# A change to a kernel

A Trainium2 kernel in Tile for eight cores. Each change is traced through the code before it is run; then its result is given, and at the end why.

## The inputs

From the reference program:

~~~python
kernel_name = 'mk_prb_d1_jaxref_r4_a7467f'
~~~

The reference program's inputs, by name, type and shape, before any split over the cores:

~~~text
L0_attn_x: bfloat16 [4, 1024, 512]
L0_attn_qkv_w: bfloat16 [1536, 512]
L0_attn_qkv_norm_w: bfloat16 [512]
L0_attn_proj_w: bfloat16 [512, 512]
L0_attn_proj_norm_w: bfloat16 [512]
L0_attn_norm_w: bfloat16 [512]
L0_attn_s: bfloat16 [16]
L0_ffn_w_gate: bfloat16 [2048, 512]
L0_ffn_w_up: bfloat16 [2048, 512]
L0_ffn_w_down: bfloat16 [512, 2048]
~~~

## The kernel

This version passes the check below.

~~~python
from concourse import mybir
import concourse.bass as bass
from concourse.libnrt import PhysicalAddress
from concourse.replica_groups import (
    get_dma_mask_from_physical,
    logical_to_physical_core_id,
)
BF = mybir.dt.bfloat16
F32 = mybir.dt.float32
ACT = mybir.ActivationFunctionType
ALU = mybir.AluOpType
AX = mybir.AxisListType
G8 = [list(range(8))]
ALL = ("core_a", "core_b", "hbm")
EPS = 1.1920928955078125e-07
def input_shard_spec():
    return {
        "L0_attn_x": (("core_a", "core_b"), "hbm", None),
        "L0_attn_qkv_w": (("core_a", "core_b"), "hbm"),
        "L0_attn_proj_w": (ALL, None),
        "L0_attn_qkv_norm_w": ("hbm",),
        "L0_ffn_w_gate": (ALL, None),
        "L0_ffn_w_up": (ALL, None),
        "L0_ffn_w_down": (None, ALL),
    }
def kernel(tc, ins, outs):
    with (
        tc.sbuf_pool(name="sb", bufs=1) as sb,
        tc.sbuf_pool(name="wk", bufs=3) as wk,
        tc.psum_pool(name="ps", bufs=1) as ps,
        tc.manual_schedule(),
    ):
        _body(tc, ins, outs, sb, wk, ps)
def _body(tc, ins, outs, sb, wk, ps):
    nc = tc.nc
    x = ins["L0_attn_x"]
    out = outs[0]
    wg, wu, wd = ins["L0_ffn_w_gate"], ins["L0_ffn_w_up"], ins["L0_ffn_w_down"]
    wq, wp = ins["L0_attn_qkv_w"], ins["L0_attn_proj_w"]
    s_in = ins["L0_attn_s"]
    PE, V, S, P = nc.tensor, nc.vector, nc.scalar, nc.gpsimd
    def T(shape, dt, name, tag=None):
        return sb.tile(shape, dt, name=name, tag=tag or name)
    def MM(dt=F32, n=512):
        return ps.tile([128, n], dt, name="mm", tag="mm", bufs=4)
    def SC(dt=F32):
        return ps.tile([128, 512], dt, name="sc", tag="sc", bufs=4)
    g_nat = [T([128, 512], BF, f"g_nat{j}", f"qT{j}") for j in range(2)]
    u_nat = T([128, 512], BF, "u_nat", "qT2")
    u_blk = T([128, 4, 2, 64], BF, "u_blk", "qT3")
    a_all = T([128, 1024], BF, "a_all", "y10")
    p_blk = T([128, 2, 4, 32], BF, "p_blk")
    d_blk = T([128, 16, 64], BF, "d_blk", "y11")
    wg2, wu2 = (w.rearrange("(p j) c -> j p c", j=2) for w in (wg, wu))
    x_sb = [T([128, 512], BF, f"x_sb{t}") for t in range(4)]
    def load_x(eng, t):
        eng.dma_start(out=x_sb[t][:], in_=x[0, t * 128:(t + 1) * 128, :])
    load_x(nc.sync, 0)
    nc.scalar.dma_start(out=g_nat[0][:], in_=wg2[0])
    load_x(nc.sync, 1)
    load_x(nc.scalar, 2)
    load_x(nc.sync, 3)
    nc.sync.dma_start(out=u_nat[:], in_=wu2[0])
    nc.sync.dma_start(out=g_nat[1][:], in_=wg2[1])
    s_bc = T([128, 16], BF, "s_bc")
    s_pg = T([128, 4], BF, "s_pg")
    qnw = T([128, 2], BF, "qnw")
    nwp = T([128, 2, 4], BF, "nwp")
    def late_loads():
        qs = wq.rearrange("(m j) (b f) -> b j m f", j=32, b=4)
        for b in range(4):
            nc.sync.dma_start(out=a_all[32 * b:32 * b + 32, 0:768].rearrange("p (m f) -> p m f", m=12), in_=qs[b])
        nc.sync.dma_start(out=a_all[:, 768:], in_=wp[:, :].flatten().rearrange("(p f) -> p f", p=128))
        nc.sync.dma_start(out=qnw[:], in_=ins["L0_attn_qkv_norm_w"][:].rearrange("(p k) -> p k", p=128))
        nc.sync.dma_start(out=s_bc[:], in_=s_in[:].unsqueeze(0).broadcast_to([128, 16]))
        for i in range(4):
            src = s_in[:].rearrange("(g i) -> i g", i=4)[i:i + 1, :].broadcast_to([32, 4])
            nc.sync.dma_start(out=s_pg[32 * i:32 * i + 32, :], in_=src)
        for w, name in enumerate(("L0_attn_norm_w", "L0_attn_proj_norm_w")):
            nw = ins[name][:].rearrange("(g i e) -> g e i", g=4, i=4)
            for g in range(4):
                nc.sync.dma_start(out=nwp[32 * g:32 * g + 32, w], in_=nw[g])
        us = wu2[1].rearrange("(a j) (h b f) -> b h j a f", a=4, h=2, b=4)
        ds = wd.rearrange("(m j) (b f) -> b j m f", j=32, b=4)
        for b in range(4):
            for h in range(2):
                nc.sync.dma_start(out=u_blk[32 * b:32 * b + 32, :, h], in_=us[b, h])
        ps = wp.rearrange("(m j) (b f) -> b j m f", j=32, b=4)
        for b in range(4):
            for m in range(2):
                nc.sync.dma_start(out=p_blk[32 * b:32 * b + 32, m].rearrange("p k i -> p (k i)"), in_=ps[b][:, m])
        for b in range(4):
            nc.sync.dma_start(out=d_blk[32 * b:32 * b + 32], in_=ds[b])
    GW = [T([128, 8, 512], BF, f"GW{j}") for j in range(2)]
    UW = [T([128, 8, 512], BF, f"UW{j}") for j in range(2)]
    AW = T([128, 8, 2, 384], BF, "AW")
    PW = T([128, 8, 4, 64], BF, "PW")
    DW = T([128, 8, 2, 512], BF, "DW")
    ST = T([128, 8, 2], F32, "ST")
    FG = T([128, 9, 128], BF, "FG")
    O = [T([128, 8, 512], BF, f"O{t}") for t in range(4)]
    ident = T([128, 128], BF, "ident")
    ones = T([128, 128], BF, "ones")
    V.memset(ones[:], 1.0)
    P.affine_select(ident[:], ones[:], [[-1, 128]], ALU.is_equal, 0.0, base=0, channel_multiplier=1)
    warm = T([128, 512], BF, "warm")
    V.memset(warm[:], 0.0)
    wact = T([128, 1], F32, "wact")
    S.activation(wact[:], ones[:, 0:1], ACT.Sqrt)
    epsv = T([128, 1], F32, "epsv")
    V.memset(epsv[:], 1e-5)
    nhalf = T([128, 4], F32, "nhalf")
    V.memset(nhalf[:], -0.5)
    V.memset(FG[:, 0], 0.0)
    Sl = T([128, 4, 4, 32], F32, "Sl")
    Sin = T([128, 4, 32], F32, "Sin")
    pid = V.partition_id()
    slot = V.snap((pid & 1) * pid)
    coll = tc.collective(
        replica_groups=G8,
        shared_outs=[b[:] for b in (*GW, *UW, AW, PW, DW, ST, FG)],
        sems=9,
    )
    cc = coll.__enter__()
    sem = cc.sems
    def gather(dst, src, k):
        inc = cc.remote_dma_broadcast_einops(dst, src, remote_sem=sem[k], repeat="R p f -> S p R f")
        return k, inc, dst
    def arrived(h):
        k, inc, dst = h
        cc.wait_inc(sem[k], inc, acquire=[dst])
    def both(h1, h2, *dst):
        assert h1[0] == h2[0]
        cc.wait_inc(sem[h1[0]], h1[1] + h2[1], acquire=list(dst))
    def trans(blocks, pt):
        for i, b in enumerate(blocks):
            PE.transpose(pt[:, i * 128:(i + 1) * 128], b, ident[:])
        return pt
    def ktiles(t):
        v = t[:].rearrange("p (h i k) -> p h k i", h=2, k=2)
        return [v[:, k // 2, k % 2] for k in range(4)]
    gT = [T([128, 512], BF, f"gT{j}") for j in range(2)]
    uT = [T([128, 512], BF, f"uT{j}", f"uT{j}") for j in range(2)]
    dT = T([128, 2, 512], BF, "dT")
    xT = T([128, 4, 512], BF, "xT")
    mv = T([128, 4, 2], F32, "mv")
    std = T([128, 4], F32, "std")
    rstd = T([128, 4], F32, "rstd")
    xn = [T([128, 512], BF, f"xn{t}", f"v2{t}") for t in range(4)]
    def warmup(n):
        p = MM()
        for _ in range(n):
            PE.matmul(p[:, 0:256], warm[:, 0:128], warm[:, 0:256], start=True, stop=True)
    def bn(t):
        bs = wk.tile([128, 6], F32, name="bs", tag="bs", bufs=4)
        V.bn_stats(bs[:], x_sb[t][:])
        return bs
    def stdv(lo, hi):
        S.activation(std[:, lo:hi], mv[:, lo:hi, 1], ACT.Sqrt, bias=epsv[:, 0:1])
    def recip(lo, hi):
        V.reciprocal(rstd[:, lo:hi], std[:, lo:hi])
    def xnorm(t):
        V.tensor_scalar(xn[t][:], x_sb[t][:], mv[:, t, 0:1], rstd[:, t:t + 1], ALU.subtract, ALU.mult)
    def xevac(eng, t, pt):
        eng(xT[:, :, t * 128:(t + 1) * 128], pt[:].rearrange("p (k c) -> p k c", k=4))
    warmup(8)
    b0 = bn(0)
    V.bn_aggr(mv[:, 0], b0[:])
    pga = trans(ktiles(g_nat[0])[0:2], SC(BF))
    S.copy(gT[0][:, 0:256], pga[:, 0:256])
    stdv(0, 1)
    pgb = trans(ktiles(g_nat[0])[2:4], SC(BF))
    S.copy(gT[0][:, 256:512], pgb[:, 0:256])
    S.copy(a_all[0:1, 0:1], ones[0:1, 0:1])
    late_loads()
    warmup(5)
    hG0a = gather(GW[0][:, :, 0:256], gT[0][:, 0:256], 0)
    hG0b = gather(GW[0][:, :, 256:512], gT[0][:, 256:512], 1)
    b1 = bn(1)
    recip(0, 1)
    V.bn_aggr(mv[:, 1], b1[:])
    stdv(1, 2)
    sq = T([128, 512], BF, "sq", "vN3")
    ssq = T([128, 1], F32, "ssq")
    S.activation(sq[:], x_sb[3][:], ACT.Copy, scale=1.0 / 512, accum_out=mv[:, 3, 0:1])
    S.activation(sq[:], x_sb[3][:], ACT.Square, scale=-1.0, bias=mv[:, 3, 0:1], accum_out=ssq[:])
    xnorm(0)
    px0 = trans(ktiles(xn[0]), SC(BF))
    recip(1, 2)
    xnorm(1)
    xevac(V.tensor_copy, 0, px0)
    xevac(S.copy, 1, trans(ktiles(xn[1]), SC(BF)))
    pu0 = trans(ktiles(u_nat), SC(BF))
    pg1 = trans(ktiles(g_nat[1]), SC(BF))
    b2 = bn(2)
    V.tensor_scalar(mv[:, 3, 1:2], ssq[:], 1.0 / 512, None, ALU.mult)
    V.bn_aggr(mv[:, 2], b2[:])
    stdv(2, 4)
    V.tensor_copy(uT[0][:], pu0[:])
    S.copy(gT[1][:], pg1[:])
    S.activation(wact[:], ones[:, 0:1], ACT.Silu)
    recip(2, 4)
    xnorm(2)
    xnorm(3)
    sil = [[None] * 8 for j in range(2)]
    gu = [[T([128, 512], BF, f"gu{j}_{r}") for r in range(8)] for j in range(2)]
    def gate_mm(j, r, p, lo, hi, ks=range(4), first=True):
        for k in ks:
            PE.matmul(p[:, lo:hi], GW[j][:, r, k * 128:(k + 1) * 128], xT[:, k, lo:hi], start=first and k == 0, stop=k == 3)
    def gate_silu(j, r, p):
        sil[j][r] = wk.tile([128, 512], BF, name="sil", tag="sil", bufs=9)
        S.activation(sil[j][r][:], p[:], ACT.Silu)
    def gate(j, r):
        p = MM()
        gate_mm(j, r, p, 0, 512)
        gate_silu(j, r, p)
    def up_mm(j, r, p):
        for k in range(4):
            PE.matmul(p[:], UW[j][:, r, k * 128:(k + 1) * 128], xT[:, k], start=k == 0, stop=k == 3)
    def up(j, r, p=None):
        if p is None:
            p = SC() if j and r < 4 else MM()
            up_mm(j, r, p)
        V.tensor_tensor(gu[j][r][:], p[:], sil[j][r][:], ALU.mult)
    arrived(hG0a)
    arrived(hG0b)
    pgs = [MM() for _ in range(4)] + [SC() for _ in range(2)]
    for r in range(6):
        gate_mm(0, r, pgs[r], 0, 128, (0, 1))
    for r in range(6):
        gate_mm(0, r, pgs[r], 128, 256, (0, 1), False)
    gate_mm(0, 0, pgs[0], 0, 256, (2, 3))
    xevac(V.tensor_copy, 2, trans(ktiles(xn[2]), SC(BF)))
    gate_mm(0, 1, pgs[1], 0, 256, (2, 3))
    xevac(V.tensor_copy, 3, trans(ktiles(xn[3]), SC(BF)))
    gate_mm(0, 2, pgs[2], 0, 256, (2, 3))
    gate_mm(0, 3, pgs[3], 0, 256, (2, 3))
    gate_mm(0, 4, pgs[4], 0, 256, (2, 3))
    gate_mm(0, 5, pgs[5], 0, 256, (2, 3))
    asum = T([128, 2], F32, "asum")
    V.tensor_reduce(asum[:, 0:1], a_all[:, 0:768], AX.X, ALU.add, apply_absolute_value=True)
    V.tensor_reduce(asum[:, 1:2], a_all[:, 768:], AX.X, ALU.add, apply_absolute_value=True)
    hST = gather(ST[:], asum[:], 3)
    hU0 = gather(UW[0][:], uT[0][:], 2)
    hG1 = gather(GW[1][:], gT[1][:], 4)
    for r in range(6):
        gate_mm(0, r, pgs[r], 256, 512)
        gate_silu(0, r, pgs[r])
    rt = T([128, 4], F32, "rt")
    r2 = T([128, 4], F32, "r2")
    tmp4 = T([128, 4], F32, "tmp4")
    V.tensor_tensor(tmp4[:], rstd[:], rstd[:], ALU.mult)
    V.tensor_tensor(tmp4[:], tmp4[:], mv[:, :, 1], ALU.mult)
    V.tensor_scalar(tmp4[:], tmp4[:], EPS, None, ALU.add)
    P.tensor_tensor(rt[:], tmp4[:], nhalf[:], ALU.pow)
    P.tensor_tensor(r2[:], rt[:], rt[:], ALU.mult)
    diff = T([128, 128], F32, "diff")
    P.iota(diff[:], [[1, 128]], base=0, channel_multiplier=-1, allow_small_or_imprecise_dtypes=True)
    tau = T([128, 128], F32, "tau")
    P.iota(tau[:], [[1, 128]], base=0, channel_multiplier=0, allow_small_or_imprecise_dtypes=True)
    rev = T([128, 1], F32, "rev")
    P.iota(rev[:], [[0, 1]], base=128, channel_multiplier=-1, allow_small_or_imprecise_dtypes=True)
    sneg_bc = T([128, 16], F32, "sneg_bc")
    V.tensor_scalar(sneg_bc[:], s_bc[:], -1.0, None, ALU.mult)
    V.tensor_scalar(diff[:], diff[:], 0.0, None, ALU.max)
    md = [T([128, 2, 4, 128], F32, f"md{i}", ("o2", "oS")[i]) for i in range(2)]
    for g in range(4):
        P.tensor_tensor(md[g // 2][:, g % 2], diff[:].unsqueeze(1).broadcast_to([128, 4, 128]),
                        sneg_bc[:, 4 * g:4 * g + 4].unsqueeze(2).broadcast_to([128, 4, 128]), ALU.mult)
    P.memset(Sl[:, 0], 0.0)
    arrived(hST)
    st_sum = T([128, 2], F32, "st_sum")
    st_hi = T([128, 2], BF, "st_hi")
    st_lo = T([128, 2], BF, "st_lo")
    V.tensor_reduce(st_sum[:], ST[:].rearrange("p r c -> p c r"), AX.X, ALU.add)
    V.tensor_copy(st_hi[:], st_sum[:])
    V.tensor_tensor(st_lo[:], st_sum[:], st_hi[:], ALU.subtract)
    gate(0, 6)
    psb = SC()
    PE.matmul(psb[:, 0:2], ones[:], st_hi[:], start=True, stop=False)
    PE.matmul(psb[:, 0:2], ones[:], st_lo[:], start=False, stop=True)
    mw = T([128, 2], F32, "mw")
    V.tensor_scalar(mw[:, 0:1], psb[:, 0:1], 1.0 / (1536 * 512), 1e-5, ALU.mult, ALU.max)
    V.tensor_scalar(mw[:, 1:2], psb[:, 1:2], 1.0 / (512 * 512), 1e-5, ALU.mult, ALU.max)
    thr = T([128, 2, 2], F32, "thr")
    V.tensor_scalar(thr[:, 0], mw[:], 0.5, None, ALU.mult)
    V.tensor_scalar(thr[:, 1], mw[:], -0.5, None, ALU.mult)
    qn = T([128, 1024], BF, "qn", "y12")
    lt = T([128, 1024], BF, "lt", "y13")
    def ternary(src, lo, hi, c):
        V.tensor_scalar(lt[:, lo:hi], src, thr[:, 1, c:c + 1], None, ALU.is_lt)
        V.tensor_scalar(qn[:, lo:hi], src, thr[:, 0, c:c + 1], None, ALU.is_gt)
        V.tensor_tensor(qn[:, lo:hi], qn[:, lo:hi], lt[:, lo:hi], ALU.subtract)
    qnw_f = T([128, 2], F32, "qnw_f")
    V.tensor_copy(qnw_f[:], qnw[:])
    ternary(a_all[:, 0:768], 0, 768, 0)
    gate(0, 7)
    arrived(hU0)
    p00 = MM()
    up_mm(0, 0, p00)
    aT = T([128, 2, 384], BF, "aT")
    aB = T([128, 2, 384], BF, "aB", "wkv")
    V.transpose(aB[:].rearrange("p t (m j) -> p t m j", j=32), qn[:, 0:768].rearrange("p (m i t) -> p t m i", i=32, t=2))
    for k in range(2):
        V.tensor_scalar(aT[:, k], aB[:, k], qnw_f[:, k:k + 1], None, ALU.mult)
    hA = gather(AW[:].rearrange("p r k c -> p r (k c)"), aT[:].rearrange("p k c -> p (k c)"), 5)
    sneg_pg = T([128, 4], F32, "sneg_pg")
    V.tensor_scalar(sneg_pg[:], s_pg[:], -1.0, None, ALU.mult)
    lamr = T([128, 16], BF, "lamr")
    S.activation(lamr[:], sneg_bc[:], ACT.Exp, scale=rev[:, 0:1])
    lamT = T([128, 4], F32, "lamT")
    S.activation(lamT[:], sneg_pg[:], ACT.Exp, scale=128.0)
    lamTb = lamT[:].unsqueeze(2).broadcast_to([128, 4, 32])
    lamp = T([128, 4, 4], F32, "lamp")
    for c in range(4):
        S.activation(lamp[:, c], sneg_pg[:], ACT.Exp, scale=128.0 * c)
    lam = T([128, 4, 128], BF, "lam")
    for g in range(4):
        S.activation(lam[:, g], tau[:], ACT.Exp, scale=sneg_pg[:, g:g + 1])
    mask = T([128, 16, 128], BF, "mask")
    def causal(g):
        P.affine_select(mask[:, 4 * g:4 * g + 4], mask[:, 4 * g:4 * g + 4], [[0, 4], [1, 128]], ALU.is_ge, 0.0, base=0, channel_multiplier=-1)
    for g in range(4):
        S.activation(mask[:, 4 * g:4 * g + 4], md[g // 2][:, g % 2], ACT.Exp)
        causal(g)
    for r in range(8):
        up(0, r, None if r else p00)
    S.activation(wact[:], ones[:, 0:1], ACT.Silu)
    nw_f = T([128, 4], F32, "nw_f")
    V.tensor_copy(nw_f[:], nwp[:, 0])
    npw = T([128, 4], F32, "npw")
    V.tensor_tensor(npw[:], nwp[:, 0], nwp[:, 1], ALU.mult)
    qT = [T([128, 512], BF, f"qT{g}") for g in range(4)]
    q2T = [T([128, 512], BF, f"q2T{g}") for g in range(4)]
    kT = [T([128, 512], BF, f"kT{g}") for g in range(4)]
    vN = [T([128, 512], BF, f"vN{c}") for c in range(4)]
    v2 = [T([128, 512], BF, f"v2{c}") for c in range(4)]
    def qk(j):
        p = MM()
        for k in range(4):
            PE.matmul(p[:], AW[:, (j // 3) * 2 + k // 2, k % 2, (j % 3) * 128:(j % 3) * 128 + 128], xT[:, k], start=k == 0, stop=k == 3)
        return p
    arrived(hA)
    uT4 = uT[1][:].rearrange("p (h t a j) -> p h a t j", h=2, t=2, a=4)
    for h in range(2):
        V.transpose(uT4[:, h], u_blk[:, :, h].rearrange("p a (i t) -> p a t i", t=2))
    kB = T([128, 4, 4, 128], BF, "kB", "o2")
    kN = T([128, 4, 4, 4, 32], BF, "kN", "oS")
    kD = nc.dram_tensor("k_blocks", [128, 4, 4, 128], BF)
    for g in range(4):
        p = qk(4 + g)
        S.copy(kT[g][:], p[:])
        V.transpose(kB[:, g].rearrange("p b (c d) -> p b c d", c=4), kT[g][:].rearrange("p (c b t) -> p b c t", c=4, b=4))
        nc.sync.dma_start(out=kD[:, :, g], in_=kB[:, g])
    for b in range(4):
        nc.sync.dma_start(out=kN[32 * b:32 * b + 32], in_=kD[:, b].rearrange("(h t) g c -> t h (g c)", h=4))
    ternary(p_blk[:].rearrange("p m k i -> p (m k i)"), 768, 1024, 1)
    pT = T([128, 256], BF, "pT")
    V.transpose(pT[:].rearrange("p (k m j) -> p m k j", k=4, m=2), qn[:, 768:].rearrange("p (m k i) -> p m k i", m=2, k=4))
    V.transpose(dT[:].rearrange("p t (m j) -> p t m j", m=16), d_blk[:].rearrange("p m (i t) -> p t m i", t=2))
    for c in range(4):
        p = MM()
        for lo, hi, r0, m0 in ((0, 128, 4, 256), (128, 512, 6, 0)):
            for k in range(4):
                PE.matmul(p[:, lo:hi], xT[:, k, c * 128:(c + 1) * 128], AW[:, r0 + k // 2, k % 2, m0:m0 + hi - lo], start=k == 0, stop=k == 3)
        S.mul(vN[c][:], p[:], r2[:, c:c + 1])
        P.tensor_tensor(
            v2[c][:].rearrange("p (h e) -> p h e", h=16),
            vN[c][:].rearrange("p (h e) -> p h e", h=16),
            lamr[:].unsqueeze(2).broadcast_to([128, 16, 32]), ALU.mult)
    def q_group(g):
        p = qk(g)
        S.copy(qT[g][:], p[:])
        P.tensor_tensor(
            q2T[g][:].rearrange("p (c t) -> p c t", c=4), qT[g][:].rearrange("p (c t) -> p c t", c=4),
            lam[:, g].unsqueeze(1).broadcast_to([128, 4, 128]), ALU.mult)
    q_group(0)
    q_group(1)
    q_group(2)
    q_group(3)
    arrived(hG1)
    oS = T([128, 4, 512], BF, "oS")
    o2 = T([128, 4, 512], BF, "o2")
    w2 = [T([128, 512], BF, f"w2{i}", f"kT{i}") for i in range(4)]
    def score_mm(g):
        sc4 = [SC() for _ in range(4)]
        for c in range(4):
            for i in range(4):
                PE.matmul(
                    sc4[i][:, c * 128:(c + 1) * 128],
                    kT[g][32 * i:32 * i + 32, c * 128:(c + 1) * 128],
                    qT[g][32 * i:32 * i + 32, c * 128:(c + 1) * 128],
                    start=True, stop=True, tile_position=(32 * i, 0))
        return sc4
    def score_mask(g, i, sc):
        if g < 3:
            Pm = T([128, 512], BF, f"P{g}_{i}")
        else:
            Pm = T([128, 512], BF, f"P{g}_{i}", f"y1{i}")
        eng = V
        halves = 1
        if g == 3 and i in (0, 3) or g < 3 and i == 0:
            halves = 2 if (g, i) == (3, 0) else 1
            raw = T([128, 512], BF, f"raw{g}_{i}", f"gT{(g + (i > 0)) % 2}")
            n = 512 // halves
            for q in range(halves):
                S.copy(raw[:, q * n:q * n + n], sc[:, q * n:q * n + n])
            eng, sc = V if i else P, raw
        n = 4 // halves
        for q in range(halves):
            cols = slice(q * n * 128, (q + 1) * n * 128)
            eng.tensor_tensor(
                Pm[:, cols].rearrange("p (c t) -> p c t", c=n), sc[:, cols].rearrange("p (c t) -> p c t", c=n),
                mask[:, 4 * g + i].unsqueeze(1).broadcast_to([128, n, 128]), ALU.mult)
        return Pm
    def scores(g):
        sc4 = score_mm(g)
        return [score_mask(g, i, sc4[i]) for i in range(4)]
    def cross():
        po = [MM() for _ in range(4)]
        for c in range(4):
            cols = slice(c * 128, (c + 1) * 128)
            for g in range(4):
                for i in range(4):
                    PE.matmul(po[i][32 * g:32 * g + 32, cols], St[32 * i:32 * i + 32, c, g], q2T[g][32 * i:32 * i + 32, cols],
                              start=c == 0, stop=False, tile_position=(32 * i, 32 * g))
        return po
    def intra(i, p):
        for c in range(4):
            cols = slice(c * 128, (c + 1) * 128)
            for g in range(4):
                h = 4 * g + i
                PE.matmul(p[32 * g:32 * g + 32, cols], vN[c][:, 32 * h:32 * h + 32], Ps[g][i][:, cols],
                          start=False, stop=c == 3, tile_position=(0, 32 * g))
        S.activation(o2[:, i], p[:], ACT.Square)
        S.activation(w2[i][:], p[:], ACT.Square, scale=nw_f[:, i:i + 1])
        S.mul(oS[:, i], p[:], npw[:, i:i + 1])
    pkv = MM()
    for c in range(4):
        for g in range(4):
            for i in range(4):
                h = 4 * g + i
                PE.matmul(
                    pkv[32 * i:32 * i + 32, c * 128 + 32 * g:c * 128 + 32 * g + 32],
                    kN[:, i, g, c], v2[c][:, 32 * h:32 * h + 32],
                    start=True, stop=True, tile_position=(0, 32 * i))
    wkv = T([128, 4, 4, 32], F32, "wkv")
    pkv4 = pkv[:].rearrange("p (c g e) -> p c g e", c=4, g=4)
    V.tensor_tensor(wkv[:], pkv4, lamp[:, ::-1].unsqueeze(3).broadcast_to([128, 4, 4, 32]), ALU.mult)
    Fb = T([128, 128], BF, "Fb")
    with nc.allow_low_precision(reason="sum of four terms, rounded once to the bf16 payload"):
        V.tensor_reduce(Fb[:], wkv[:].rearrange("p c g e -> p (g e) c"), AX.X, ALU.add)
    hF = gather(FG[:, 1:9], Fb[:], 6)
    hU1 = gather(UW[1][:], uT[1][:], 8)
    hD = gather(DW[:].rearrange("p r k c -> p r (k c)"), dT[:].rearrange("p k c -> p (k c)"), 7)
    hP = gather(PW[:].rearrange("p r k c -> p r (k c)"), pT[:], 7)
    S.copy(Sl[:, 1:4], pkv4[:, 0:3])
    stmp = T([128, 4, 32], F32, "stmp")
    for c in range(2, 4):
        P.tensor_tensor(stmp[:], Sl[:, c - 1], lamTb, ALU.mult)
        P.tensor_tensor(Sl[:, c], Sl[:, c], stmp[:], ALU.add)
    Ps = [scores(0)]
    gate(1, 0)
    gate(1, 1)
    gate(1, 2)
    arrived(hF)
    Sd = T([128, 4, 4, 32], F32, "Sd", "wkv")
    fin = FG[:, bass.ds(slot, 1)].rearrange("p o (g e) -> p (o g) e", g=4)
    V.tensor_copy(Sin[:], fin)
    P.tensor_tensor(Sd[:], Sin[:].unsqueeze(1).broadcast_to([128, 4, 4, 32]), lamp[:].unsqueeze(3).broadcast_to([128, 4, 4, 32]), ALU.mult)
    St = T([128, 4, 4, 32], BF, "St")
    P.tensor_tensor(St[:], Sd[:], Sl[:], ALU.add)
    Ps.append(scores(1))
    gate(1, 3)
    gate(1, 4)
    Ps.append(scores(2))
    gate(1, 5)
    gate(1, 6)
    Ps.append(scores(3))
    gate(1, 7)
    arrived(hU1)
    up(1, 0)
    po = cross()
    for i in range(4):
        intra(i, po[i])
    for r in range(1, 8):
        up(1, r)
        if r in (3, 4, 5):
            V.tensor_tensor(o2[:, 0], o2[:, 0], o2[:, r - 2], ALU.add)
            P.tensor_tensor(w2[0][:], w2[0][:], w2[r - 2][:], ALU.add)
    both(hD, hP, DW[:], PW[:])
    coll.__exit__(None, None, None)
    coll = tc.collective(replica_groups=G8, shared_outs=[o[:] for o in O], sems=9)
    cc = coll.__enter__()
    sem = cc.sems
    m3 = T([128, 1], F32, "m3")
    V.tensor_tensor(m3[:], mw[:, 0:1], mw[:, 0:1], ALU.mult)
    V.tensor_tensor(m3[:], m3[:], mw[:, 0:1], ALU.mult)
    gt = T([128, 4], F32, "gt")
    V.tensor_scalar(gt[:], rt[:], m3[:, 0:1], 32.0 ** -0.5, ALU.mult, ALU.mult)
    g2 = T([128, 4], F32, "g2")
    V.tensor_tensor(g2[:], gt[:], gt[:], ALU.mult)
    pss = SC()
    for t in range(4):
        cols = slice(t * 128, (t + 1) * 128)
        PE.matmul(pss[:, 2 * t:2 * t + 1], o2[:, 0, cols], ones[:, 0:1], start=True, stop=True)
        PE.matmul(pss[:, 2 * t + 1:2 * t + 2], w2[0][:, cols], ones[:, 0:1], start=True, stop=True)
    ms = T([128, 4, 2], F32, "ms")
    V.tensor_scalar(ms[:].rearrange("p t c -> p (t c)"), pss[:, 0:8], 1.0 / 512, None, ALU.mult)
    t1 = T([128, 4], F32, "t1")
    V.tensor_tensor(t1[:], g2[:], ms[:, :, 0], ALU.mult)
    i1 = T([128, 4], F32, "i1")
    V.tensor_scalar(t1[:], t1[:], 1e-6, None, ALU.add)
    P.tensor_tensor(i1[:], t1[:], nhalf[:], ALU.pow)
    A1 = T([128, 4], F32, "A1")
    V.tensor_tensor(A1[:], gt[:], i1[:], ALU.mult)
    t2 = T([128, 4], F32, "t2")
    V.tensor_tensor(t2[:], A1[:], A1[:], ALU.mult)
    V.tensor_tensor(t2[:], t2[:], ms[:, :, 1], ALU.mult)
    i2 = T([128, 4], F32, "i2")
    V.tensor_scalar(t2[:], t2[:], EPS, None, ALU.add)
    P.tensor_tensor(i2[:], t2[:], nhalf[:], ALU.pow)
    B1 = T([128, 4], F32, "B1")
    V.tensor_tensor(B1[:], A1[:], i2[:], ALU.mult)
    V.tensor_scalar(B1[:], B1[:], mw[:, 1:2], None, ALU.mult)
    y1 = [T([128, 512], F32, f"y1{t}") for t in range(4)]
    def proj(t):
        p = SC()
        for k in range(4):
            PE.matmul(p[:].rearrange("p (q c) -> p q c", q=8), oS[:, k, t * 128:(t + 1) * 128],
                      PW[:, :, k], start=k == 0, stop=k == 3)
        V.scalar_tensor_tensor(y1[t][:], p[:], B1[:, t:t + 1], x_sb[t][:], ALU.mult, ALU.add)
    proj(0)
    proj(1)
    proj(2)
    proj(3)
    out_v = out.rearrange("b (h n p) d -> n p (b h) d", p=128, n=4)
    ot = [O[t][:, 0] for t in range(4)]
    every = [(0, 8)]
    split = [(0, 4), (4, 8)]
    pieces = [(t, lo, lo + 256, 1 + t, every) for t in range(2) for lo in (0, 256)]
    pieces += [(2, 0, 256, 3, every), (2, 256, 512, 4, every), (3, 0, 256, 5, split), (3, 256, 512, 7, split)]
    loc = sem[0]
    for b in (uT[1], dT, pT):
        P.memset(b[0:1, 0:1] if b is not dT else b[0:1, 0, 0:1], 0.0)
    cc.wait_entry_barrier(synchronizes=[o[:] for o in O])
    def down(t, lo, hi, k, groups):
        p = MM()
        c = 0
        for step in ((128, 64, 64) if (t, hi) == (3, 512) else (hi - lo,)):
            cols = slice(lo + c, lo + c + step)
            n = 0
            for j in range(2):
                for r in range(8):
                    PE.matmul(p[:, 0:step], gu[j][r][:, t * 128:(t + 1) * 128], DW[:, r, j, cols], start=n == 0, stop=n == 15)
                    n += 1
            V.tensor_tensor(ot[t][:, cols], p[:, 0:step], y1[t][:, cols], ALU.add)
            c += step
            if c < hi - lo:
                p = MM()
        for arm in tc.SwitchCoreId([mybir.EngineType.Pool, mybir.EngineType.SP], n=128):
            r = arm.logical % 8
            base = arm.logical - r
            tgt = logical_to_physical_core_id(base)
            pa = PhysicalAddress.from_phys(tgt)
            masks = [get_dma_mask_from_physical(logical_to_physical_core_id(base + q), tgt) for q in range(8)]
            if r:
                q = [a <= r < b for a, b in groups].index(True)
                cc.remote_dma(O[t][:, r, lo:hi], ot[t][:, lo:hi], remote_sem=sem[k + q], pid=pa.pnc, routing_id=pa.rid,
                              dma_engine_mask=masks[r], local_sem=loc)
                if t == 3 and hi == 512:
                    cc.wait_inc(loc, masks[r].bit_count() * len(pieces), acquire_for_writing=[o for o in ot], block_collective=True)
            else:
                last = (t, hi) == (3, 512)
                if last:
                    nc.sync.dma_start(out=out_v[t, :, 0:1, lo:hi], in_=O[t][:, 0:1, lo:hi])
                whole = t < 2
                for q, (a, b) in enumerate(groups if hi == 512 or not whole else ()):
                    total = sum(m.bit_count() for m in masks[max(a, 1):b])
                    first = 0 if whole else lo
                    cc.wait_inc(sem[k + q], total * (1 + whole), acquire=[O[t][:, max(a, 1):b, first:hi]])
                    a = max(a, int(last))
                    parts = ((a, 4), (4, b)) if t == 1 else ((a, b),)
                    for a, b in parts:
                        nc.sync.dma_start(out=out_v[t, :, a:b, first:hi], in_=O[t][:, a:b, first:hi])
    for piece in pieces:
        down(*piece)
    coll.__exit__(None, None, None)
~~~

## The check

Each version is built for the chip and then run in the instruction-level simulator with its race detector on. The run must end, and the outputs must be finite and agree with the reference within bounds. A version can fail by a data race, a semaphore race, a deadlock, NaN or inf, wrong values, a read of memory that it has not written, or a refusal by the build. The simulator fills memory that was never written with NaN and refuses most reads of bytes that still belong to an earlier tile. Tile gives a tile its slot at its first write; tiles of one tag take their slots in the order in which the code first writes them, while other ready work may be reordered; a deadlock over slots is found when the kernel is built. The race detector takes semaphore waits and drains, with what follows from them, as order. Queue order serves between TensorE's matmuls and transposes, except in the row-tile case below; on another engine it does not order a compute instruction's write after an earlier compute instruction's read, whatever the distance. It also counts as data races, when nothing orders them, two engines on one PSUM bank and 32-partition quadrant, reads included; two matmuls from different row tiles of one tiling mode into one bank and quadrant; and two Pool instructions in which different Q7 cores both read or both write the same 16 partitions, the cores being counted from each operand's start partition. A wait on an engine's compute instruction covers its earlier compute instructions. Most reads of SBUF or PSUM bytes last written under another tensor's name are refused, padding included.

## Change 1, to the kernel above

~~~diff
--- before.py
+++ after.py
@@ -53,8 +53,14 @@
     d_blk = T([128, 16, 64], BF, "d_blk", "y11")
     wg2, wu2 = (w.rearrange("(p j) c -> j p c", j=2) for w in (wg, wu))
     x_sb = [T([128, 512], BF, f"x_sb{t}") for t in range(4)]
+    turned = (1, 2)
     def load_x(eng, t):
-        eng.dma_start(out=x_sb[t][:], in_=x[0, t * 128:(t + 1) * 128, :])
+        if t in turned:
+            for j in range(2):
+                lo = t * 128 + 64 * (1 - j)
+                eng.dma_start(out=x_sb[t][64 * j:64 * j + 64, :], in_=x[0, lo:lo + 64, :])
+        else:
+            eng.dma_start(out=x_sb[t][:], in_=x[0, t * 128:(t + 1) * 128, :])
     load_x(nc.sync, 0)
     nc.scalar.dma_start(out=g_nat[0][:], in_=wg2[0])
     load_x(nc.sync, 1)
@@ -87,8 +93,7 @@
                 nc.sync.dma_start(out=u_blk[32 * b:32 * b + 32, :, h], in_=us[b, h])
         ps = wp.rearrange("(m j) (b f) -> b j m f", j=32, b=4)
         for b in range(4):
-            for m in range(2):
-                nc.sync.dma_start(out=p_blk[32 * b:32 * b + 32, m].rearrange("p k i -> p (k i)"), in_=ps[b][:, m])
+            nc.sync.dma_start(out=p_blk[32 * b:32 * b + 32].rearrange("p m k i -> p m (k i)"), in_=ps[b])
         for b in range(4):
             nc.sync.dma_start(out=d_blk[32 * b:32 * b + 32], in_=ds[b])
     GW = [T([128, 8, 512], BF, f"GW{j}") for j in range(2)]
@@ -262,7 +267,11 @@
     P.iota(rev[:], [[0, 1]], base=128, channel_multiplier=-1, allow_small_or_imprecise_dtypes=True)
     sneg_bc = T([128, 16], F32, "sneg_bc")
     V.tensor_scalar(sneg_bc[:], s_bc[:], -1.0, None, ALU.mult)
+    V.tensor_scalar(diff[64:128, 0:64], diff[64:128, 0:64], 128.0, None, ALU.add)
     V.tensor_scalar(diff[:], diff[:], 0.0, None, ALU.max)
+    rev_t = T([128, 1], F32, "rev_t")
+    V.tensor_scalar(rev_t[0:64], rev[0:64], -64.0, None, ALU.add)
+    V.tensor_scalar(rev_t[64:128], rev[64:128], 64.0, None, ALU.add)
     md = [T([128, 2, 4, 128], F32, f"md{i}", ("o2", "oS")[i]) for i in range(2)]
     for g in range(4):
         P.tensor_tensor(md[g // 2][:, g % 2], diff[:].unsqueeze(1).broadcast_to([128, 4, 128]),
@@ -308,6 +317,8 @@
     V.tensor_scalar(sneg_pg[:], s_pg[:], -1.0, None, ALU.mult)
     lamr = T([128, 16], BF, "lamr")
     S.activation(lamr[:], sneg_bc[:], ACT.Exp, scale=rev[:, 0:1])
+    lamr_t = T([128, 16], BF, "lamr_t")
+    S.activation(lamr_t[:], sneg_bc[:], ACT.Exp, scale=rev_t[:, 0:1])
     lamT = T([128, 4], F32, "lamT")
     S.activation(lamT[:], sneg_pg[:], ACT.Exp, scale=128.0)
     lamTb = lamT[:].unsqueeze(2).broadcast_to([128, 4, 32])
@@ -319,10 +330,15 @@
         S.activation(lam[:, g], tau[:], ACT.Exp, scale=sneg_pg[:, g:g + 1])
     mask = T([128, 16, 128], BF, "mask")
     def causal(g):
-        P.affine_select(mask[:, 4 * g:4 * g + 4], mask[:, 4 * g:4 * g + 4], [[0, 4], [1, 128]], ALU.is_ge, 0.0, base=0, channel_multiplier=-1)
+        for j in range(2):
+            m = mask[64 * j:64 * j + 64, 4 * g:4 * g + 4, 64 * j:64 * j + 64]
+            P.affine_select(m, m, [[0, 4], [1, 64]], ALU.is_ge, 0.0, base=0, channel_multiplier=-1)
     for g in range(4):
         S.activation(mask[:, 4 * g:4 * g + 4], md[g // 2][:, g % 2], ACT.Exp)
         causal(g)
+    lam_t = T([128, 4, 128], BF, "lam_t")
+    for j in range(2):
+        P.tensor_copy(lam_t[:, :, 64 * j:64 * j + 64], lam[:, :, 64 - 64 * j:128 - 64 * j])
     for r in range(8):
         up(0, r, None if r else p00)
     S.activation(wact[:], ones[:, 0:1], ACT.Silu)
@@ -367,13 +383,13 @@
         P.tensor_tensor(
             v2[c][:].rearrange("p (h e) -> p h e", h=16),
             vN[c][:].rearrange("p (h e) -> p h e", h=16),
-            lamr[:].unsqueeze(2).broadcast_to([128, 16, 32]), ALU.mult)
+            (lamr_t if c in turned else lamr)[:].unsqueeze(2).broadcast_to([128, 16, 32]), ALU.mult)
     def q_group(g):
         p = qk(g)
         S.copy(qT[g][:], p[:])
-        P.tensor_tensor(
-            q2T[g][:].rearrange("p (c t) -> p c t", c=4), qT[g][:].rearrange("p (c t) -> p c t", c=4),
-            lam[:, g].unsqueeze(1).broadcast_to([128, 4, 128]), ALU.mult)
+        q4, q24 = (a[g][:].rearrange("p (c t) -> p c t", c=4) for a in (qT, q2T))
+        for cs, l in ((slice(0, 4, 3), lam), (slice(1, 3), lam_t)):
+            P.tensor_tensor(q24[:, cs], q4[:, cs], l[:, g].unsqueeze(1).broadcast_to([128, 2, 128]), ALU.mult)
     q_group(0)
     q_group(1)
     q_group(2)
@@ -382,6 +398,10 @@
     oS = T([128, 4, 512], BF, "oS")
     o2 = T([128, 4, 512], BF, "o2")
     w2 = [T([128, 512], BF, f"w2{i}", f"kT{i}") for i in range(4)]
+    def seen(c, j):
+        if (c in turned) == (j == 1):
+            return 0, 128
+        return (64, 128) if j else (0, 64)
     def score_mm(g):
         sc4 = [SC() for _ in range(4)]
         for c in range(4):
@@ -425,13 +445,18 @@
                     PE.matmul(po[i][32 * g:32 * g + 32, cols], St[32 * i:32 * i + 32, c, g], q2T[g][32 * i:32 * i + 32, cols],
                               start=c == 0, stop=False, tile_position=(32 * i, 32 * g))
         return po
-    def intra(i, p):
-        for c in range(4):
-            cols = slice(c * 128, (c + 1) * 128)
-            for g in range(4):
-                h = 4 * g + i
-                PE.matmul(p[32 * g:32 * g + 32, cols], vN[c][:, 32 * h:32 * h + 32], Ps[g][i][:, cols],
-                          start=False, stop=c == 3, tile_position=(0, 32 * g))
+    def intra(pair, po):
+        for ab in (pair, pair[::-1]):
+            for n, c in enumerate((0, 1, 3, 2)):
+                for j in ((1, 0) if c in turned else (0, 1)):
+                    i = ab[j]
+                    lo, hi = seen(c, j)
+                    for g in range(4):
+                        h = 4 * g + i
+                        PE.matmul(po[i][32 * g:32 * g + 32, c * 128 + lo:c * 128 + hi],
+                                  vN[c][64 * j:64 * j + 64, 32 * h:32 * h + 32], Ps[g][i][64 * j:64 * j + 64, c * 128 + lo:c * 128 + hi],
+                                  start=False, stop=n == 3 and ab is not pair, tile_position=(64 * j, 32 * g))
+    def squares(i, p):
         S.activation(o2[:, i], p[:], ACT.Square)
         S.activation(w2[i][:], p[:], ACT.Square, scale=nw_f[:, i:i + 1])
         S.mul(oS[:, i], p[:], npw[:, i:i + 1])
@@ -481,8 +506,10 @@
     arrived(hU1)
     up(1, 0)
     po = cross()
-    for i in range(4):
-        intra(i, po[i])
+    for pair in ((0, 1), (2, 3)):
+        intra(pair, po)
+        for i in pair:
+            squares(i, po[i])
     for r in range(1, 8):
         up(1, r)
         if r in (3, 4, 5):
@@ -580,9 +607,10 @@
                     first = 0 if whole else lo
                     cc.wait_inc(sem[k + q], total * (1 + whole), acquire=[O[t][:, max(a, 1):b, first:hi]])
                     a = max(a, int(last))
-                    parts = ((a, 4), (4, b)) if t == 1 else ((a, b),)
-                    for a, b in parts:
-                        nc.sync.dma_start(out=out_v[t, :, a:b, first:hi], in_=O[t][:, a:b, first:hi])
+                    rows = ((0, 64), (64, 0)) if t in turned else ((0, 0),)
+                    n = 128 // len(rows)
+                    for o, i in rows:
+                        nc.sync.dma_start(out=out_v[t, o:o + n, a:b, first:hi], in_=O[t][i:i + n, a:b, first:hi])
     for piece in pieces:
         down(*piece)
     coll.__exit__(None, None, None)
~~~

### Trace

1. The diff, in order.
   - `load_x`: for t in (1, 2), two 64-partition DMAs into `x_sb[t]`, halves swapped.
   - `late_loads`: the two `m` DMAs into `p_blk` become one per b.
   - `diff[64:128, 0:64]` gains 128; new `rev_t`, `lamr_t`.
   - `causal`: two 64x64 `affine_select` blocks per group instead of one full block.
   - New `lam_t`, copied on Pool.
   - `v2` and `q2T` use the turned factors for chunks 1 and 2; `seen` is added.
   - `intra` takes a pair of heads, contracts over 64 partitions at `tile_position=(64 * j, 32 * g)`, and writes the `mm` banks `po[i]`; `squares` is split off.
   - Output DMAs: turned tiles leave in two halves; the split for t == 1 goes.

2. Loads. For t=1, j=0: partitions 0-63 take rows 192-255. For j=1: partitions 64-127 take rows 128-191. Position p therefore holds token (p+64)%128, and both halves are written. `bn`, `xnorm` and `y1` work per partition, so they keep this order. Output: `(0, 64), (64, 0)` sends partitions 64-127 to rows 0-63 and 0-63 to rows 64-127, which undoes it. The one full DMA for t=1 covers `a:b` = 0..8, the same range as the old parts. The waits on `sem[k + q]` are unchanged, as the remote sends are. Closed.

3. `p_blk`. `wp` has 64 rows here, so `ps[b]` is [32, 2, 128]. The destination is [32, 2, (4 32)=128]. Same shape, partition in dim 0, each byte written once. Closed.

4. Decay factors. `rev` is 128-p. For a turned chunk the need is 128-token: p=0 has token 64, need 64, and `rev_t` = 128-64; p=64 has token 0, need 128, and `rev_t` = 64+64. Last, p=127: token 63, need 65, value 1+64. `lam_t` columns 0-63 come from `lam` columns 64-127 and the reverse: column 0 has tau 64, correct. `slice(0, 4, 3)` names chunks 0 and 3, `slice(1, 3)` names 1 and 2. Every part of `lam_t` and `q2T` is written before its read. Values close.

5. Mask. Row s in 64..127, column t in 0..63 of a turned chunk has distance t-s+128, between 1 and 127: the added 128 gives it, before the max with 0. The diagonal blocks keep t-s and get the causal cut with local indices. The (0,1) block keeps t-s for normal chunks. `seen(0, 0)` = (0,128), `seen(0, 1)` = (64,128), `seen(1, 1)` = (0,128), `seen(1, 0)` = (0,64). So the block that must not count is skipped in each kind. Closed for values.

6. Space. The large tiles come to 206,400 bytes per partition (gathered weights 65,536, `ST` and `FG` 2,368, `O` 32,768, `gu` 16,384, `sil` 9,216, `P` tiles 12,288, the q/k/v tiles 20,480, `y1` 8,192, the rest 39,168). About 43 padded small slots add 1,440: 207,840. The change adds 1,024 + 32 + 32 = 1,088, giving 208,928. The Trainium skill's SBUF page leaves about 208 KiB = 212,992. It fits.

7. Pool order around `causal`. Could start partition 64 matter? `m = mask[64 * j:...]` with j=1 starts at 64, so core 0 reads and writes partitions 64-79. A full-width Pool instruction serves those partitions with core 4. After `causal(3)` comes `P.tensor_copy(lam_t...)`, full width, whose inputs are `lam` from ScalarE. No data dependency makes it wait for the last select, since their bytes differ. By the check's wording, different cores both writing the same 16 partitions is a race. If that wording also needs the same bytes, this pair is harmless, and later Pool reads of `mask` depend on the select's write. The suspicion stays open as a possible race.

8. `intra`, pair (0, 1). The calls come after `cross()`, which writes `po[i]` from row tile 32*i in a 32-row mode. The new matmuls have a 64-row contraction, another mode.
   - First pass, ab=(0,1): j=0 writes `po[0]` from row tile 0, j=1 writes `po[1]` from row tile 64. Each bank sees one row tile here.
   - Chunk order is 0, 1, 3, 2. In the last chunk, c=2 is turned, so j=1 goes first: four matmuls into `po[1]` columns 256-383, row tile 64. Then j=0: four into `po[0]` columns 256-319, row tile 0.
   - Second pass, ab=(1,0): c=0, j=0 gives i=1: row tile 0 writes `po[1]` columns 0-127 at partitions 32g. Then j=1 gives i=0: row tile 64 writes `po[0]`.

9. Is row tile 64's write of `po[1]` ordered before row tile 0's write of it? The instructions between are four row-tile-0 matmuls into `po[0]`. They do not depend on row tile 64. There is no wait, reader or engine change between passes: `squares` runs only after both. The columns differ at that seam, but bank and quadrant are the same. Later the same columns meet as well: chunk 0 of `po[1]` is added by row tile 64 over 64-127 in pass one and by row tile 0 over 0-127 in pass two.

10. Does queue order close it? The Trainium skill's PSUM page says different row tiles may not access one bank at the same time and that software must synchronise them; it measures a collision error, or silently wrong sums at small widths. The check likewise exempts row tiles from TensorE queue order. The framework gives two TensorE instructions only queue order, so no semaphore is added. The four-matmul gap is a distance, not an order. The TensorE page's observation that matmuls end in program order does not override that explicit rule; it also describes overlapping execution. Finding: a race on `po[1]`, and symmetrically on `po[0]`.

11. Accumulation. `start=False` everywhere in `intra` and `start=c == 0` in `cross()` leave each quadrant's group running from cross. Clearing hazards: in `cross`, only chunk 0 has the flag, and each po[i] quadrant g is cleared once. `stop` has no effect on the chip. Pair (2, 3) repeats step 8 on `po[2]` and `po[3]`. The slices at partition 64 match `tile_position` 64, and 32-partition outputs match 32g, so operand starts are legal. Values would be right if ordered.

12. Weighing. Arithmetic, loads, output rows and space hold. The Pool pair of step 7 is a possible earlier race; the PSUM pair of steps 8-10 exists on every schedule, as all the matmuls stand on one queue with no wait. Both are data races. The forecast is a data race: row tiles 0 and 64 of the 64-row mode writing one `mm` bank and quadrant when the second pass of `intra` swaps the heads.

Verdict before the run: it fails with a data race (chance of passing: 12 in 100).

### Result

The version failed with a data race.

~~~text
concourse.bass_interp.WorkerRaceCondition: Worker process crashed during simulation: 3 (exit code 1), 4 (exit code 1), 5 (exit code 1), 6 (exit code 1), 7 (exit code 1), 8 (exit code 1)
Worker 3 raised bass_rust.PsumBankConflict: PSUM bank conflict (core 2): PE WRITE(mm_981) and the earlier PE WRITE(mm_981) both use PSUM bank 1, partitions 0-31, and nothing orders them: the earlier instruction is PE instruction #920 and engine PE is only synchronized with PE instructions through #734. PSUM collision: two Tensor Engine matmuls from different row tiles (stationary operands at SBUF partitions 64 and 0, tiling mode 64x32) write the same PSUM bank quadrant (partitions 0-31 and 0-31) without ordering. The PE array runs different row tiles of one tiling mode concurrently; on trn2 th [cut]
Prior Instruction I-1072 :  PE Matmult out=[dt.float32@mm_981_set+256:[[512, 32], [1, 128]]] in=[dt.bfloat16@P0_1_811_set+33024:[[512, 64], [1, 128]], dt.bfloat16@vN2_572_set+32800:[[512, 64], [1, 32]]] start_tensor_calc=False stop_tensor_calc=False tile_size=(64, 32) tile_position=(64, 0) ldweights=False  layer=timed_kernel
Current Instruction I-1080 :  PE Matmult out=[dt.float32@mm_981_set:[[512, 32], [1, 128]]] in=[dt.bfloat16@P0_1_811_set:[[512, 64], [1, 128]], dt.bfloat16@vN0_570_set+32:[[512, 64], [1, 32]]] start_tensor_calc=False stop_tensor_calc=False tile_size=(64, 32) tile_position=(0, 0) ldweights=False  layer=timed_kernel
Prior Instruction Traceback:
File "kernel.py", line 33, in kernel
_body(tc, ins, outs, sb, wk, ps)
File "kernel.py", line 510, in _body
intra(pair, po)
File "kernel.py", line 456, in intra
PE.matmul(po[i][32 * g:32 * g + 32, c * 128 + lo:c * 128 + hi],
~~~

## Trying a fix

Steps 8 to 10 found it: `mm_981` takes I-1072 from row tile 64 (`P0_1`, offset 33024) and I-1080 from row tile 0 (offset 0), while PE is synchronized only through #734. A waited-for reader of each bank between its two passes would order them. The printed message is cut.

~~~diff
--- before.py
+++ after.py
@@ -446,4 +446,5 @@
                               start=c == 0, stop=False, tile_position=(32 * i, 32 * g))
         return po
+    turn = T([128, 4, 8], F32, "turn")
     def intra(pair, po):
         for ab in (pair, pair[::-1]):
@@ -457,4 +458,7 @@
                                   vN[c][64 * j:64 * j + 64, 32 * h:32 * h + 32], Ps[g][i][64 * j:64 * j + 64, c * 128 + lo:c * 128 + hi],
                                   start=False, stop=n == 3 and ab is not pair, tile_position=(64 * j, 32 * g))
+            if ab is pair:
+                for i in pair:
+                    V.tensor_copy(turn[:, i], po[i][:, ::64])
     def squares(i, p):
         S.activation(o2[:, i], p[:], ACT.Square)
~~~

Each copy reads all four quadrants, with a column inside every matmul range of both passes. VectorE must wait for pass one, and the first rewrite of that bank must wait for VectorE, so both pairs are ordered. The columns were filled by `cross()`, so no NaN is read. `turn` adds 128 bytes, giving 209,056. The remaining risks are a mid-group PSUM read being refused, and a later fault in the output or values that the race hid. Chance of passing: 81 in 100.

The patched version stopped with an error in the simulator.

~~~text
concourse.bass_interp.WorkerFailure: Worker process crashed during simulation: 1 (exit code 1), 2 (exit code 1), 3 (exit code 1), 4 (exit code 1), 5 (exit code 1), 6 (exit code 1), 7 (exit code 1), 8 (exit code 1)
Worker 1 raised RuntimeError: Attempt to read from psum tensor mm_981 but that data is in the middle of an accumulation group.
(The other workers' errors are in this exception's `raised`, and on stderr.)
~~~

### A second try, on top of the first

The run shows the first patch fell short: it got no verdict on the order, as its copy is refused. Worker 1 names `mm_981`, "in the middle of an accumulation group". `cross()` opens each group with `start=c == 0`, and `intra` sets `stop` only where `ab is not pair`, in the second pass. `V.tensor_copy(turn[:, i], po[i][:, ::64])` reads between the passes, so its group is open. A repair can make PE wait for pass one without reading `po`. A marker matmul into an `SC()` bank closes its own group; VectorE copies it, and a second matmul consumes the copy. VectorE's wait covers PE's earlier matmuls, and PE's wait on VectorE stands before pass two. Stopping and resuming the group would instead rest on how the simulator treats a resumed group. Both pairs get the marker.

~~~diff
--- before.py
+++ after.py
@@ -446,5 +446,5 @@
                               start=c == 0, stop=False, tile_position=(32 * i, 32 * g))
         return po
-    turn = T([128, 4, 8], F32, "turn")
+    turn = T([128, 1], BF, "turn")
     def intra(pair, po):
         for ab in (pair, pair[::-1]):
@@ -459,6 +459,8 @@
                                   start=False, stop=n == 3 and ab is not pair, tile_position=(64 * j, 32 * g))
             if ab is pair:
-                for i in pair:
-                    V.tensor_copy(turn[:, i], po[i][:, ::64])
+                q = SC()
+                PE.matmul(q[:, 0:1], ones[:], ones[:, 0:1], start=True, stop=True)
+                V.tensor_copy(turn[:], q[:, 0:1])
+                PE.matmul(q[:, 1:2], ones[:], turn[:], start=True, stop=True)
     def squares(i, p):
         S.activation(o2[:, i], p[:], ACT.Square)
~~~

Only closed marker groups are read, so the refusal goes. The chain PE, VectorE, PE lies between the passes and covers every earlier matmul. It relies on the manual schedule keeping the second marker before pass two, since no operand ties them. The `sc` slots were released by earlier readers, so no slot deadlock is expected, and `turn` needs one padded slot. Output rows and values remain unproved by a run. Chance of passing: 77 in 100.

The patched version passed the check.

The passing run confirms that a waited marker between the passes orders both banks of each pair, and that the turned chunks' values and output rows agree with the reference. It does not show which edge was needed, and the patched version was not run on a chip. The patch cures the fault and keeps the whole change. At two seams PE now waits for VectorE. No other place needs mending.

## Why change 1 failed

The rule is in the check and on the Trainium skill's PSUM page: matmuls of different row tiles of one mode may not use one bank and quadrant unordered, and queue order does not serve. Before the change `intra` contracted over all 128 rows at `tile_position=(0, 32 * g)`, so no accumulator changed its row tile there. A chip could be harmed, as nothing keeps the two writes apart: the page measured error 1004 for such pairs at four or more fp32 columns, and silently wrong sums at 1-2.

The trace in hindsight. Steps 8 to 10 decided it. One detail in step 2 is false: `t == 1` is in `turned`, so its output leaves in two 64-partition DMAs, each over `a:b` = 0..8, and not in one full DMA; the rows and the verdict are unaffected.

Step 7's suspicion did not come true. The patched version keeps the half-height `affine_select` and the full-width copy into `lam_t`, and it passes the race detector.

The same run covers `po[0]`, the repeat for heads (2, 3) and the values of the turned chunks, none of which the first report had reached.

To carry over. Where matmuls use more than one row tile, list the row tile of every matmul into each PSUM bank and quadrant, and look for a real wait wherever it changes within one tiling mode; disjoint columns and intervening matmuls are not an order.
